# A change to a kernel

A Trainium2 kernel in raw Bass. Each change is traced through the code before it is run; then its result is given, and at the end why.

## The inputs

From the reference program:

~~~python
kernel_name = 'mk_macaron_d2_jaxref_r8_fb8bf7'
~~~

The reference program's inputs, by name, type and shape:

~~~text
L0_attn_x: float32 [1, 2048, 128]
L0_attn_qkv_w: float32 [384, 128]
L0_attn_qkv_b: float32 [384]
L0_attn_proj_w: float32 [128, 128]
L0_attn_proj_b: float32 [128]
L0_ffn_gate_w: float32 [8, 128]
L0_ffn_w1: float32 [8, 128, 128]
L0_ffn_b1: float32 [8, 128]
L0_ffn_w2: float32 [8, 128, 128]
L0_ffn_b2: float32 [8, 128]
L0_ffn_w3: float32 [8, 128, 128]
L0_ffn_b3: float32 [8, 128]
L0_ffn_sw1: float32 [256, 128]
L0_ffn_sw2: float32 [256, 128]
L0_ffn_sw3: float32 [128, 256]
L1_attn_q_w: float32 [128, 128]
L1_attn_q_b: float32 [128]
L1_attn_k_w: float32 [128, 128]
L1_attn_k_b: float32 [128]
L1_attn_v_w: float32 [128, 128]
L1_attn_v_b: float32 [128]
L1_attn_o_w: float32 [128, 128]
L1_attn_o_b: float32 [128]
L1_attn_ln1_w: float32 [128]
L1_attn_ln1_b: float32 [128]
L1_attn_ln2_w: float32 [128]
L1_attn_ln2_b: float32 [128]
L1_attn_dec_w: float32 [128, 16]
L1_attn_dec_b: float32 [16]
L1_attn_f1_w: float32 [128, 512]
L1_attn_f1_b: float32 [512]
L1_attn_f2_w: float32 [512, 128]
L1_attn_f2_b: float32 [128]
L1_ffn_w_router: float32 [128, 8]
L1_ffn_w1: float32 [8, 128, 256]
L1_ffn_w3: float32 [8, 128, 256]
L1_ffn_w2: float32 [8, 256, 128]
L1_ffn_sw1: float32 [128, 256]
L1_ffn_sw3: float32 [128, 256]
L1_ffn_sw2: float32 [256, 128]
~~~

## The kernel

This version passes the check below. Parts that the changes do not touch are left out, as marked.

~~~python
import concourse.bass as bass
from concourse import mybir
from contextlib import ExitStack
F32 = mybir.dt.float32
BF16 = mybir.dt.bfloat16
ALU = mybir.AluOpType
ACT = mybir.ActivationFunctionType
AX = mybir.AxisListType
P = 128
D = 128
T = 2048
TILES = T // P
CHUNK = 512
CHUNKS = T // CHUNK
# ... lines 15 to 21 left out
HD = D // H
# ... lines 23 to 26 left out
GH = 4
GROUPS = H // GH
# ... lines 29 to 31 left out
VC = HD + 1
LEAD = 12
HOLE = 3
PART_RING = 4
P_RING = 2
class Chain:
    def __init__(self, engine, sem, before=0):
        self.engine, self.sem, self.before, self.count = engine, sem, before, 0
# ... lines 40 to 45 left out
        self.nc, self.stack, self.calls = nc, stack, 0
        self.in_use, self.cleared, self.free = [], [], []
    def sb(self, name, shape, dt=F32, stack=None):
        return (stack or self.stack).enter_context(self.nc.sbuf_tensor(name, shape, dt))
    def sem(self, name):
        handle = self.free.pop() if self.free else self.stack.enter_context(self.nc.semaphore(f"{name}_{self.calls}_{len(self.in_use)}"))
        self.in_use.append(handle)
        return handle
# ... lines 54 to 60 left out
def setup(m, w):
# ... lines 62 to 78 left out
    with ExitStack() as stack:
# ... lines 80 to 83 left out
        block = stack.enter_context(nc.Block())
        @block.sync
        def _(sp):
            sp.dma_start(m.X[:, :, :], w["L0_attn_x"][0].rearrange("(t p) d -> p t d", p=P)).then_inc(loaded_x, 16)
            sp.dma_start(graw[:, :], w["L0_ffn_gate_w"]).then_inc(loaded_gate, 16)
            for i, (src, n) in enumerate(raw):
                sp.dma_start(wraw[:, ends[i] - n:ends[i], :], src).then_inc(loaded[i], 16)
            at = 0
            for src, n in m.biases:
                sp.dma_start(braw[at:at + n, :], src).then_inc(loaded_small, 16)
                at += n
# ... lines 95 to 120 left out
        def _(pe):
            pe.wait_ge(ident_ready, 1)
            pe.wait_ge(loaded_gate, 16)
            nc.tensor.transpose(m.ps[:, 4, 0:E], graw[:, :], m.ident[0:E, 0:E]).then_inc(gate_turned, 1)
            for i in range(0, n_raw, 4):
                if i // 4 >= 4:
                    pe.wait_ge(stored, i // 4 - 3)
                for j in range(i, min(i + 4, n_raw)):
                    for k, (_, n) in enumerate(raw):
                        if j == ends[k] - n:
                            pe.wait_ge(loaded[k], 16)
                    last = nc.tensor.transpose(m.ps[:, i // 4 % 4, (j - i) * P:(j - i + 1) * P], wraw[:, j, :], m.ident[:, :])
                last.then_inc(turned, 1)
                if i == 12:
                    ahead.transpose(pe, 0)
                if i == 16:
                    pe.wait_ge(gate_stored, 1)
                    ahead.logits(pe, 0)
            pe.wait_ge(loaded_small, 16 * len(m.biases))
            nb = m.bias_rows
            nc.tensor.transpose(m.ps[:, 5, 0:nb], braw[:, :], m.ident[0:nb, 0:nb]).then_inc(turned, 1)
            pe.wait_ge(consts_ready, 1)
            ahead.transpose_gates(pe, 0)
        @block.scalar
        def _(act):
            ahead.squares(act, 0)
            ahead.store_xT(act, 0)
            ahead.exps(act, 0)
        @block.vector
        def _(dve):
            dve.wait_ge(loaded_x, 16)
            ahead.sums(dve, 0)
            ahead.variances(dve, 0)
            ahead.normalise(dve, 0)
            dve.wait_ge(gate_turned, 1)
            nc.vector.tensor_copy(m.gateT[:, :], m.ps[:, 4, 0:E]).then_inc(gate_stored, 1)
            for i in range(0, n_raw, 4):
                n = min(4, n_raw - i)
                dve.wait_ge(turned, i // 4 + 1)
                nc.vector.tensor_copy(m.wT[:, i:i + n, :], m.ps[:, i // 4 % 4, 0:n * P]).then_inc(stored, 1)
                if i == 20:
                    ahead.shift(dve, 0)
                if i == 28:
                    ahead.compare(dve, 0)
            dve.wait_ge(turned, (n_raw + 3) // 4 + 1)
            step = Chain(dve, steps)
            step(nc.vector.tensor_copy(m.biasT[:, :], m.ps[:, 5, 0:m.bias_rows]))
            nc.vector.tensor_scalar(m.qk_bias[:, 0:1], m.qk_bias_raw[:, 0:1], float(HD) ** -0.5, None, ALU.mult)
            nc.vector.tensor_copy(m.qk_bias[:, 1:2], m.qk_bias_raw[:, 1:2])
            dve.wait_ge(consts_ready, 1)
            ahead.rank_gates(dve, 0)
            ahead.pack(dve, 0)
            ahead.store_gates(dve, 0)
class Norm:
    def __init__(self, m, stack, name, src, dst=None, banks=None, scale=None, bias=None, first=0):
        self.m, self.src, self.banks, self.scale, self.bias = m, src, banks, scale, bias
# ... lines 177 to 190 left out
    def sums(self, step, c):
        nc, t = self.m.nc, self.tiles(c)
        step(nc.vector.reduce_sum(self.total[:, t], self.src[:, t, :], AX.X))
        step(nc.vector.tensor_scalar(self.mean[:, t], self.total[:, t], 1.0 / D, None, ALU.mult))
        nc.vector.tensor_tensor(self.centred[:, t, :], self.src[:, t, :], self.mean[:, t].unsqueeze(2).to_broadcast([P, TPC, D]),
                                ALU.subtract).then_inc(self.s_centred, 1)
    def variances(self, step, c):
# ... lines 198 to 200 left out
        nc.vector.tensor_scalar(self.var[:, t], self.total2[:, t], 1.0 / D, LN_EPS, ALU.mult, ALU.add)\
            .then_inc(self.s_var_ready, 1)
    def normalise(self, dve, c):
        nc, t = self.m.nc, self.tiles(c)
        dve.wait_ge(self.s_rstd_ready, self.count(c))
        nc.vector.tensor_tensor(self.dst[:, t, :], self.centred[:, t, :], self.rstd[:, t].unsqueeze(2).to_broadcast([P, TPC, D]),
                                ALU.mult).then_inc(self.s_normed, 1)
# ... lines 208 to 218 left out
    def store_xT(self, act, c):
# ... lines 220 to 224 left out
        else:
            nc.scalar.activation(out, bank, ACT.Identity, bias=self.bias, scale=self.scale).then_inc(self.s_xT_ready, 1)
# ... lines 227 to 240 left out
class Prepare:
# ... lines 242 to 292 left out
        for sem in (self.s_centred, self.s_squared, self.s_var_ready, self.s_rstd_ready, self.s_normed, self.s_turned,
                    self.s_logits_ready, self.s_shifted, self.s_exped, self.s_packed_ready, self.s_gates_turned):
            pool.sem_inc(sem, 1)
        pool.sem_inc(self.s_route_steps, self.route_steps())
    def sums(self, dve, c):
# ... lines 298 to 301 left out
        step(nc.vector.tensor_scalar(self.mean[:, :], self.total[:, :], 1.0 / D, None, ALU.mult))
        nc.vector.tensor_tensor(self.centred[:, :, :], x, self.mean[:, :].unsqueeze(2).to_broadcast([P, TPC, D]),
                                ALU.subtract).then_inc(self.s_centred, 1)
    def variances(self, dve, c):
# ... lines 306 to 309 left out
        nc.vector.tensor_scalar(self.var[:, :], self.total2[:, :], 1.0 / D, LN_EPS, ALU.mult, ALU.add)\
            .then_inc(self.s_var_ready, 1)
    def normalise(self, dve, c):
        nc = self.m.nc
        dve.wait_ge(self.s_rstd_ready, c + 1)
        nc.vector.tensor_tensor(self.norm[:, :, :], self.centred[:, :, :],
                                self.rstd[:, :].unsqueeze(2).to_broadcast([P, TPC, D]), ALU.mult).then_inc(self.s_normed, 1)
# ... lines 317 to 328 left out
    def compare(self, dve, c):
# ... lines 330 to 335 left out
        step(nc.vector.tensor_tensor(self.score[:, :, :], ez, self.over_e(self.inv), ALU.mult))
# ... lines 337 to 340 left out
    def rank_gates(self, dve, c):
# ... lines 342 to 345 left out
        step(nc.vector.tensor_tensor(self.tied[:, :, :, :].rearrange(flat), self.equal[:, :, :, :].rearrange(flat), below,
                                     ALU.mult))
        step(nc.vector.tensor_tensor(self.outranked[:, :, :, :], self.higher[:, :, :, :], self.tied[:, :, :, :], ALU.add))
        step(nc.vector.reduce_sum(self.rank[:, :, :], self.outranked[:, :, :, :], AX.X))
        step(nc.vector.tensor_scalar(self.mask[:, :, :], self.rank[:, :, :], TOPK - 0.5, None, ALU.is_lt))
        step(nc.vector.tensor_tensor(self.gates[:, :, :], self.score[:, :, :], self.mask[:, :, :], ALU.mult))
    def pack(self, dve, c):
# ... lines 353 to 363 left out
        else:
            step(nc.vector.reduce_sum(self.sum[:, :], self.gates[:, :, :], AX.X))
            step(nc.vector.reciprocal(self.inv[:, :], self.sum[:, :]))
            step(nc.vector.tensor_scalar(self.inv2[:, :], self.inv[:, :], 0.5, None, ALU.mult))
            step(nc.vector.tensor_tensor(self.rest[:, :, :], self.gates[:, :, :], self.over_e(self.inv2), ALU.mult))
# ... lines 369 to 418 left out
def moe0(m, loads=(), then_moe1=False):
# ... lines 420 to 428 left out
    with ExitStack() as stack:
# ... lines 430 to 440 left out
        block = stack.enter_context(nc.Block())
        @block.sync
        def _(sp):
            for dst, src in loads:
                sp.dma_start(dst, src).then_inc(loaded, 16)
            if loads:
                sp.wait_ge(loaded, 16 * len(loads))
# ... lines 448 to 535 left out
        def _(act):
# ... lines 537 to 540 left out
            def chunk(c, more, route, n):
                for e in range(E):
# ... lines 543 to 545 left out
                    nc.scalar.activation(hid[:, e % 2, :], m.ps[:, HB, :], ACT.Silu, bias=m.b1[:, e:e + 1])\
# ... lines 547 to 550 left out
                    nc.scalar.activation(x3b[:, e % 2, :], m.ps[:, TB, :], ACT.Identity, bias=m.b3[:, e:e + 1])\
# ... lines 552 to 565 left out
        def _(dve):
            def gate_x(c, e):
# ... lines 568 to 570 left out
                nc.vector.tensor_tensor(xg[:, e % 2, :], m.ps[:, GB[e % 2], :], m.xT[:, bass.ts(c, CHUNK)], ALU.mult)\
                    .then_inc(xg_ready, 1)
            def mask_x3(c, e):
# ... lines 574 to 577 left out
                nc.vector.tensor_tensor(x3m[:, e % 2, :], m.ps[:, MB, :], x3b[:, e % 2, :], ALU.mult)\
                    .then_inc(x3m_ready, 1)
            def product(c, e):
# ... lines 581 to 584 left out
                nc.vector.scalar_tensor_tensor(out=prod[:, e % 2, :], in0=m.ps[:, YB, :], scalar=m.b2[:, e:e + 1],
                                               in1=x3m[:, e % 2, :], op0=ALU.add, op1=ALU.mult).then_inc(prod_ready, 1)
            def head(c):
                for i in range(SH0):
                    dve.wait_ge(sh_b, c * SH0 + (i + 1))
                    dve.wait_ge(sh_silu, c * SH0 + (i + 1))
                    nc.vector.tensor_tensor(shh[:, i, :], m.ps[:, TB, :], shs[:, i, :], ALU.mult).then_inc(sh_hid, 1)
                    if i == 0:
                        gate_x(c, 0)
            def update(c):
                dve.wait_ge(y_turned, c + 1)
                x_t = m.X[:, bass.ts(c, TPC), :].rearrange("p t d -> p (t d)")
                nc.vector.scalar_tensor_tensor(out=x_t, in0=m.ps[:, NB, :], scalar=0.5, in1=x_t,
                                               op0=ALU.mult, op1=ALU.add)
            def chunk(c, more, route, n):
                for e in range(E):
# ... lines 601 to 610 left out
                    if e == 1:
                        dve.wait_ge(prod_ready, c * E + 1)
                        dve.wait_ge(sh_out, c + 1)
                        nc.vector.tensor_tensor(acc[:, 0, :], m.ps[:, ZB, :], prod[:, 0, :], ALU.add).then_inc(first_sum, 1)
# ... lines 615 to 625 left out
        def _(pool):
            def chunk(c, more, route, n):
                for e in range(1, E):
                    if route and e == 1:
                        route.rstds(pool, n)
                    pool.wait_ge(prod_ready, c * E + (e + 1))
                    if e == 1:
                        pool.wait_ge(first_sum, c + 1)
                    else:
                        pool.wait_ge(summed, c * (E - 1) + (e - 1))
                    nc.gpsimd.tensor_tensor(acc[:, e % 2, :], acc[:, (e - 1) % 2, :], prod[:, e % 2, :], ALU.add)\
                        .then_inc(summed, 1)
            prep.counted(pool)
            with pool.Fori(0, CHUNKS - 1) as c:
                chunk(c, True, prep, c + 1)
            chunk(CHUNKS - 1, False, ahead, 0)
def moe1(m, out=None, then_norm=False):
# ... lines 643 to 648 left out
    with ExitStack() as stack:
# ... lines 650 to 653 left out
        after = Norm(m, stack, "after", m.X, m.xn) if then_norm else None
        block = stack.enter_context(nc.Block())
        @block.sync
        def _(sp):
            if out is not None:
                for c in range(CHUNKS):
                    sp.wait_ge(y_used, (c + 1) * NE)
                    sp.dma_start(out[0, c * CHUNK:(c + 1) * CHUNK, :].rearrange("(t p) d -> p t d", p=P),
                                 m.X[:, c * TPC:(c + 1) * TPC, :]).then_inc(stored, 16)
                sp.wait_ge(stored, 16 * CHUNKS)
# ... lines 664 to 700 left out
        def _(act):
            def chunk(c, more, norm=None):
                for e in range(NE):
                    for i in range(HID1):
                        act.wait_ge(a_ready, c * (NE * HID1) + (e * HID1 + i + 1))
                        if e >= 1:
                            act.wait_ge(hid_ready, c * (NE * HID1) + ((e - 1) * HID1 + i + 1))
                        nc.scalar.activation(silu[:, i, :], m.ps[:, AB[i], :], ACT.Silu).then_inc(silu_done, 1)
                    if more and e == 0:
                        prep.squares(act, c + 1)
                    if norm and e == 4:
                        after.squares(act, c - 1)
                    if more and e == 3:
                        prep.store_xT(act, c + 1)
            chunk(0, True)
            with act.Fori(1, CHUNKS - 1) as c:
                chunk(c, True, after)
            chunk(CHUNKS - 1, False, after)
        @block.vector
        def _(dve):
            def chunk(c, more, norm=None):
                x_t = m.X[:, bass.ts(c, TPC), :]
                cw = m.cw[:, bass.ts(c, TPC), :]
                def add(e):
# ... lines 725 to 727 left out
                    for j in range(TPC):
                        last = nc.vector.scalar_tensor_tensor(out=x_t[:, j, :], in0=m.ps[:, YB[e % 2], j * P:(j + 1) * P],
                                                              scalar=cw[:, j, e:e + 1], in1=x_t[:, j, :],
                                                              op0=ALU.mult, op1=ALU.add)
                    last.then_inc(y_used, 1)
                for e in range(NE):
                    for i in range(HID1):
# ... lines 735 to 738 left out
                        nc.vector.tensor_tensor(hid[:, e % 2, i, :], m.ps[:, BB[i], :], silu[:, i, :], ALU.mult)\
                            .then_inc(hid_ready, 1)
                    if e >= 1:
                        add(e - 1)
# ... lines 743 to 764 left out
                add(NE - 1)
# ... lines 766 to 770 left out
        def _(pool):
            prep.counted(pool)
            for c in range(1, CHUNKS):
                prep.rstds(pool, c)
                if after and c >= 2:
                    after.rstds(pool, c - 2)
                prep.exps_as_powers(pool, c)
            if after:
                after.rstds(pool, CHUNKS - 2)
def softmax_attention(m):
# ... lines 781 to 783 left out
    dram_q = nc.dram_tensor("q_parts", [PARTS, D, T], BF16, kind="Internal").ap()
    dram_k = nc.dram_tensor("k_parts", [PARTS, D, T], BF16, kind="Internal").ap()
# ... lines 786 to 788 left out
    values = m.sb("values", [P, GROUPS, TILES, GH, VC], stack=kv_stack)
    q = m.sb("q", [ROWS_M, CHUNKS, GH, CHUNK], BF16, stack=kv_stack)
    k1 = m.sb("k1", [ROWS, GH, T], BF16, stack=kv_stack)
# ... lines 792 to 795 left out
    parts_ready, parts_out, v_ready = m.sem("parts_ready"), [m.sem(f"parts_out{i}") for i in range(PART_RING)], m.sem("v_ready")
# ... lines 797 to 799 left out
    with ExitStack() as stack:
# ... lines 801 to 804 left out
        block = stack.enter_context(nc.Block())
        @block.gpsimd
        def _(pool):
            for c in range(CHUNKS):
                norm.rstds(pool, c)
            step = Chain(pool, pool_steps)
            step(nc.gpsimd.memset(own_row[:, :], 0.0))
            for i in range(PARTS):
                step(nc.gpsimd.affine_select(out=own_row[:, :], in_=own_row[:, :], compare_op=ALU.not_equal, fill=1.0,
                                             base=-(ROWS + i * GH), pattern=[[-1, GH]], channel_multiplier=1))
            nc.gpsimd.memset(zeros[:, :], 0.0)
            nc.gpsimd.memset(neg_part[:, :, :], 0.0)
        @block.tensor
        def _(pe):
            norm.transpose(pe, 0)
            norm.transpose(pe, 1)
            for n, (s, c) in enumerate(jobs):
                if s == 1 or c == 0:
                    pe.wait_ge(norm.s_xT_ready, c + 1)
                if n >= 2:
                    pe.wait_ge(hi_ready, n - 1)
                nc.tensor.matmul(m.ps[:, n % 2, :], m.qkvT[:, s, :], m.xT[:, c * CHUNK:(c + 1) * CHUNK],
                                 start=True, stop=True).then_inc(proj, 1)
                if s == 1:
                    for j in range(TPC):
                        t = c * TPC + j
                        last = nc.tensor.matmul(m.ps[:, 2 + c, j * P:(j + 1) * P], m.xT[:, t * P:(t + 1) * P],
                                                m.qkvT[:, 2, :], start=True, stop=True)
                    last.then_inc(v_ready, 1)
                    if c + 2 < CHUNKS:
                        norm.transpose(pe, c + 2)
        @block.scalar
        def _(act):
            norm.squares(act, 0)
            norm.squares(act, 1)
            norm.store_xT(act, 0)
            norm.squares(act, 2)
            norm.squares(act, 3)
            for n, (s, c) in enumerate(jobs):
                if s == 1 and c >= 1:
                    norm.store_xT(act, c)
                act.wait_ge(proj, n + 1)
                if n >= 2:
                    act.wait_ge(parts_ready, n - 1)
                nc.scalar.activation(full[:, n % 2, :], m.ps[:, n % 2, :], ACT.Identity, bias=m.qk_bias[:, s:s + 1],
                                     scale=sides[s][1]).then_inc(f32_ready, 1)
                act.wait_ge(f32_ready, n + 1)
                if n >= PART_RING:
                    act.wait_ge(parts_out[n % PART_RING], 16 * (n // PART_RING))
                nc.scalar.activation(part[:, n % PART_RING, 0, :], full[:, n % 2, :], ACT.Copy).then_inc(hi_ready, 1)
        @block.vector
        def _(dve):
            step = Chain(dve, steps)
            norm.all_chunks(step)
            nc.vector.memset(values[:, :, :, :, HD:VC], 1.0)
            for n, (s, c) in enumerate(jobs):
                dve.wait_ge(hi_ready, n + 1)
                if n >= PART_RING:
                    dve.wait_ge(parts_out[n % PART_RING], 16 * (n // PART_RING))
                step(nc.vector.tensor_tensor(rest[:, :], full[:, n % 2, :], part[:, n % PART_RING, 0, :], ALU.subtract))
                step(nc.vector.tensor_copy(part[:, n % PART_RING, 1, :], rest[:, :]))
                nc.vector.tensor_tensor(part[:, n % PART_RING, 2, :], rest[:, :], part[:, n % PART_RING, 1, :], ALU.subtract)\
                    .then_inc(parts_ready, 1)
                dve.wait_ge(parts_ready, n + 1)
                if s == 1:
                    dve.wait_ge(v_ready, c + 1)
                    for j in range(TPC):
                        nc.vector.tensor_tensor(
                            values[:, :, c * TPC + j, :, 0:HD],
                            m.ps[:, 2 + c, j * P:(j + 1) * P].rearrange("p (g h e) -> p g h e", h=GH, e=HD),
                            m.v_bias[:, :].rearrange("p (g h e) -> p g h e", h=GH, e=HD), ALU.add)
        @block.sync
        def _(sp):
# ... lines 878 to 884 left out
            def load_keys(half):
                t = slice(half * (T // 2), (half + 1) * (T // 2))
# ... lines 887 to 927 left out
    with ExitStack() as stack:
        k2 = m.sb("k2", [ROWS_M, GH, T], BF16, stack=stack)
# ... lines 930 to 941 left out
        block = stack.enter_context(nc.Block())
# ... lines 943 to 957 left out
        def load_k2(eng, g, half):
            t = slice(half * (T // 2), (half + 1) * (T // 2))
# ... lines 960 to 963 left out
        def load_v(eng, g, half):
            t = slice(half * (TILES // 2), (half + 1) * (TILES // 2))
            eng.dma_start(v[:, t, :, :], values[:, bass.ts(g, 1), t, :, :].rearrange("p g t h e -> p (g t) h e"))\
# ... lines 967 to 1020 left out
        def _(pool):
            step = Chain(pool, pool_steps)
            step(nc.gpsimd.tensor_tensor(m.X[:, :, :], m.X[:, :, :], m.proj_bias[:, :].unsqueeze(1).to_broadcast([P, TILES, D]),
                                         ALU.add))
            step(nc.gpsimd.memset(m.pick[:, :, :], 1.0))
            pick = m.pick[:, :, :].rearrange("p c (g v) -> p c g v", v=HD)
            step(nc.gpsimd.affine_select(out=pick, in_=pick, compare_op=ALU.is_ge, fill=0.0, base=0,
                                         pattern=[[0, HD], [-HD, H], [0, HD]], channel_multiplier=1))
            step(nc.gpsimd.affine_select(out=pick, in_=pick, compare_op=ALU.is_ge, fill=0.0, base=HD - 1,
                                         pattern=[[0, HD], [HD, H], [0, HD]], channel_multiplier=-1))
            step(nc.gpsimd.tensor_copy(m.same_head[:, :], m.pick[:, 0, :]))
            step(nc.gpsimd.affine_select(out=pick, in_=pick, compare_op=ALU.is_equal, fill=0.0, base=0,
                                         pattern=[[1, HD], [0, H], [-1, HD]], channel_multiplier=0))
            step(nc.gpsimd.tensor_copy(m.dec_rep[:, :].rearrange("p (h k) -> p h k", k=HD),
                                       m.dec_w[:, :].unsqueeze(2).to_broadcast([P, H, HD])))
            for v in range(HD):
                step(nc.gpsimd.tensor_copy(
                    m.v_rep[:, v, :].rearrange("p (h k) -> p h k", k=HD),
                    m.v_w[:, :].rearrange("p (h v) -> p h v", v=HD)[:, :, v:v + 1].to_broadcast([P, H, HD])))
            step(nc.gpsimd.tensor_tensor(m.own_v[:, :], m.v_b_all[:, :], m.same_head[:, :], ALU.mult))
            head = m.same_head[:, :].rearrange("p (h v) -> p h v", v=HD)[:, :, 0]
            step(nc.gpsimd.tensor_tensor(m.own_dec[:, :], m.dec_b_all[:, :], head, ALU.mult))
# ... lines 1043 to 1120 left out
        def _(act):
# ... lines 1122 to 1137 left out
            nc.scalar.activation(k2[low:ROWS_M, :, :], own_row[low:ROWS_M, :].unsqueeze(2).to_broadcast([ROWS_M - low, GH, T]),
# ... lines 1139 to 1182 left out
    with ExitStack() as stack:
        inv = m.sb("inv_den", [P, GROUPS, TPC, GH], stack=stack)
        att = m.sb("att", [P, TILES, D], stack=stack)
        attT = m.sb("attT", [P, T], stack=stack)
        ahead = Prepare(m, stack, m.gateT, True, 5, 7)
        block = stack.enter_context(nc.Block())
# ... lines 1189 to 1223 left out
        def _(pool):
            ahead.rstds(pool, 0)
        @block.scalar
        def _(act):
            for qc in range(CHUNKS):
                act.wait_ge(att_turned, qc + 1)
                nc.scalar.activation(attT[:, qc * CHUNK:(qc + 1) * CHUNK], m.ps[:, 4, :], ACT.Copy).then_inc(attT_ready, 1)
                if qc == 1:
                    ahead.squares(act, 0)
                if qc == 2:
                    ahead.store_xT(act, 0)
            ahead.exps(act, 0)
        @block.vector
        def _(dve):
            def divide(qc):
# ... lines 1239 to 1244 left out
                for g in range(GROUPS):
                    dst = att[:, qc * TPC:(qc + 1) * TPC, g * GH * HD:(g + 1) * GH * HD]
                    nc.vector.tensor_tensor(dst.rearrange("p t (h e) -> p t h e", e=HD), turned[:, g, :, :, 0:HD],
                                            inv[:, g, :, :].unsqueeze(3).to_broadcast([P, TPC, GH, HD]), ALU.mult)\
                        .then_inc(att_ready, 1)
            divide(0)
            for qc in range(CHUNKS):
# ... lines 1252 to 1255 left out
                nc.vector.tensor_tensor(x_t, m.ps[:, 6, :].rearrange("p (t d) -> p t d", d=D), x_t, ALU.add)\
# ... lines 1257 to 1271 left out
def decay_attention(m):
# ... lines 1273 to 1276 left out
    with ExitStack() as outer:
        phi = m.sb("phi" + tag, [P, 2, T], stack=outer)
        lam = m.sb("lam" + tag, [P, T], stack=outer)
        with ExitStack() as stack:
# ... lines 1281 to 1292 left out
            def _(pool):
                outer_norm.rstds(pool, CHUNKS - 1)
                for c in range(CHUNKS):
                    inner_norm.rstds(pool, c)
            @block.tensor
            def _(pe):
                inner_norm.transpose(pe, 0)
                inner_norm.transpose(pe, 1)
                for n, (s, c) in enumerate(jobs):
                    if s == 0:
                        if 1 <= c < CHUNKS - 1:
                            inner_norm.transpose(pe, c + 1)
                        pe.wait_ge(inner_norm.s_xT_ready, c + 1)
                    if n >= 4:
                        pe.wait_ge(feat_ready, n - 3)
                    nc.tensor.matmul(m.ps[:, n % 4, :], weights[s][:, :], m.xT[:, c * CHUNK:(c + 1) * CHUNK],
                                     start=True, stop=True).then_inc(proj, 1)
            @block.scalar
            def _(act):
                def features(c):
                    for s in range(3):
                        n = 3 * c + s
                        act.wait_ge(proj, n + 1)
                        if n >= 2:
                            act.wait_ge(feat_ready, n - 1)
                        if s < 2:
                            nc.scalar.activation(z[:, n % 2, :], m.ps[:, n % 4, :], ACT.Identity,
                                                 bias=m.qk1_bias[:, s:s + 1]).then_inc(z_ready, 1)
                            act.wait_ge(clipped, 2 * c + s + 1)
                            nc.scalar.activation(elow[:, n % 2, :], low[:, n % 2, :], ACT.Exp).then_inc(exped, 1)
                        else:
                            nc.scalar.activation(elow[:, n % 2, :], m.ps[:, n % 4, :], ACT.Exp, bias=m.neg_dec_b[:, 0:1],
                                                 scale=-1.0).then_inc(exped, 1)
                act.wait_ge(bias_ready, 1)
                outer_norm.squares(act, CHUNKS - 1)
                for c in range(CHUNKS):
                    inner_norm.squares(act, c)
                    if c >= 2:
                        inner_norm.store_xT(act, c - 2)
                for c in range(CHUNKS):
                    if c + 2 < CHUNKS:
                        inner_norm.store_xT(act, c + 2)
                    features(c)
            @block.vector
            def _(dve):
                step = Chain(dve, steps)
                def feature(s, c):
                    n = 3 * c + s
                    t = slice(c * CHUNK, (c + 1) * CHUNK)
                    if s < 2:
                        dve.wait_ge(z_ready, 2 * c + s + 1)
                        nc.vector.tensor_scalar(low[:, n % 2, :], z[:, n % 2, :], 0.0, None, ALU.min).then_inc(clipped, 1)
                        dve.wait_ge(exped, n + 1)
                        nc.vector.scalar_tensor_tensor(out=phi[:, s, t], in0=z[:, n % 2, :], scalar=0.0,
                                                       in1=elow[:, n % 2, :], op0=ALU.max, op1=ALU.add)\
                            .then_inc(feat_ready, 1)
                    else:
                        dve.wait_ge(exped, n + 1)
                        step(nc.vector.tensor_scalar(one_plus[:, :], elow[:, n % 2, :], 1.0, None, ALU.add))
                        step(nc.vector.reciprocal(sig[:, :], one_plus[:, :]))
                        nc.vector.tensor_scalar(lam[:, t], sig[:, :], LAM_MIN, None, ALU.max).then_inc(feat_ready, 1)
                    dve.wait_ge(feat_ready, n + 1)
                nc.vector.reduce_sum(m.v1_bias[:, :], m.own_v[:, :].rearrange("p (h v) -> p v h", v=HD), AX.X)
                nc.vector.tensor_reduce(m.neg_dec_b[:, :], m.own_dec[:, :], axis=AX.X, op=ALU.add, negate=True)\
                    .then_inc(bias_ready, 1)
                outer_norm.sums(step, CHUNKS - 1)
                inner_norm.sums(step, 0)
                outer_norm.variances(step, CHUNKS - 1)
                inner_norm.variances(step, 0)
                outer_norm.normalise(dve, CHUNKS - 1)
                inner_norm.normalise(dve, 0)
                for c in range(1, CHUNKS):
                    if c == CHUNKS - 1:
                        dve.wait_ge(outer_norm.s_normed, 1)
                    inner_norm.sums(step, c)
                    if c == CHUNKS - 1:
                        feature(0, 0)
                    inner_norm.variances(step, c)
                    if c == CHUNKS - 1:
                        feature(1, 0)
                    inner_norm.normalise(dve, c)
# ... lines 1374 to 1385 stand in the diff
            qs = m.sb("qs" + tag, [P, 2, T], stack=stack)
            den = m.sb("den" + tag, [P, 2, CHUNK], stack=stack)
            attT = m.sb("attT" + tag, [P, T], stack=stack)
            block = stack.enter_context(nc.Block())
            def weigh(dve, v):
                dve.wait_ge(both_ready, v + 1)
# ... lines 1392 to 1403 stand in the diff
                values_of(1)
                for v in range(VC):
                    if v + 2 < HD:
# ... lines 1407 to 1413 stand in the diff
                                                    start=(v == 0), stop=(v == HD - 1))
                        else:
                            last = nc.tensor.matmul(m.ps[:, 4 + c, :], m.same_head[:, :], qs[:, v % 2, c * CHUNK:(c + 1) * CHUNK],
                                                    start=True, stop=True)
                    last.then_inc(summed, 1)
                for c in range(CHUNKS):
                    pe.wait_ge(attT_ready, c + 1)
                    for j in range(TPC):
                        t = c * TPC + j
                        last = nc.tensor.matmul(m.ps[:, c, j * P:(j + 1) * P], attT[:, t * P:(t + 1) * P], m.o_w[:, :],
                                                start=True, stop=True)
                    last.then_inc(o_ready, 1)
            @block.vector
            def _(dve):
                step = Chain(dve, steps2)
                nc.vector.memset(bwd[:, 0, T - 1:T], 0.0).then_inc(edge, 1)
# ... lines 1430 to 1442 stand in the diff
                        dve.wait_ge(qs_ready, v - 1)
                    nc.vector.tensor_tensor_scan(fwd[:, v % 2, :], lam[:, :], src, 0.0, ALU.mult, ALU.add).then_inc(fwd_ready, 1)
                    nc.vector.tensor_tensor_scan(bwd[:, v % 2, 0:T - 1][:, ::-1], src[:, 1:T][:, ::-1], lam[:, 1:T][:, ::-1],
                                                 0.0, ALU.add, ALU.mult).then_inc(bwd_ready, 1)
                    if v >= 1:
                        weigh(dve, v - 1)
                weigh(dve, VC - 1)
                for c in range(CHUNKS):
                    t = slice(c * CHUNK, (c + 1) * CHUNK)
                    dve.wait_ge(summed, VC)
                    step(nc.vector.tensor_scalar(den[:, 0, :], m.ps[:, 4 + c, :], DEN_EPS, None, ALU.max))
                    step(nc.vector.reciprocal(den[:, 1, :], den[:, 0, :]))
                    nc.vector.tensor_tensor(attT[:, t], m.ps[:, c, :], den[:, 1, :], ALU.mult).then_inc(attT_ready, 1)
                    dve.wait_ge(attT_ready, c + 1)
                dve.wait_ge(bias_added, 1)
                for c in range(CHUNKS):
                    dve.wait_ge(o_ready, c + 1)
                    x_t = m.xn[:, c * TPC:(c + 1) * TPC, :]
                    nc.vector.tensor_tensor(x_t, m.ps[:, c, :].rearrange("p (t d) -> p t d", d=D), x_t, ALU.add)\
                        .then_inc(x_ready, 1)
            @block.gpsimd
            def _(pool):
                nc.gpsimd.tensor_tensor(m.xn[:, :, :], m.xn[:, :, :], m.o_bias[:, :].unsqueeze(1).to_broadcast([P, TILES, D]),
                                        ALU.add).then_inc(bias_added, 1)
                pool.wait_ge(edge, 2)
                for v in range(VC):
                    pool.wait_ge(fwd_ready, v + 1)
                    pool.wait_ge(bwd_ready, v + 1)
                    nc.gpsimd.tensor_tensor(both[:, v % 2, :], fwd[:, v % 2, :], bwd[:, v % 2, :], ALU.add).then_inc(both_ready, 1)
def gelu_ffn(m):
    nc = m.nc
    tag = m.stage()
    a_ready, hid_ready, y_ready, res_ready, yb_ready, x_ready = (m.sem("a_ready"), m.sem("hid_ready"), m.sem("y_ready"),
                                                                 m.sem("res_ready"), m.sem("yb_ready"), m.sem("x_ready"))
    with ExitStack() as stack:
        hid = m.sb("fhid" + tag, [P, 2, FFN, CHUNK], stack=stack)
        res = m.sb("fres" + tag, [P, 2, TPC, D], stack=stack)
        yb = m.sb("fyb" + tag, [P, 2, TPC, D], stack=stack)
        steps = m.sem("steps")
        norm = Norm(m, stack, "norm", m.xn, None, [6, 7], m.ln[:, 2:3], m.ln[:, 3:4])
        ahead = Prepare(m, stack, m.router, False, 6, 7)
        block = stack.enter_context(nc.Block())
        @block.gpsimd
        def _(pool):
            for c in range(CHUNKS):
                norm.rstds(pool, c)
            ahead.rstds(pool, 0)
        @block.tensor
        def _(pe):
            def up(c):
                pe.wait_ge(norm.s_xT_ready, c + 1)
                for i in range(FFN):
                    if c >= 1:
                        pe.wait_ge(hid_ready, (c - 1) * FFN + i + 1)
                    nc.tensor.matmul(m.ps[:, i, :], m.f1_w[:, i * P:(i + 1) * P], m.xT[:, c * CHUNK:(c + 1) * CHUNK],
                                     start=True, stop=True).then_inc(a_ready, 1)
            norm.transpose(pe, 0)
            norm.transpose(pe, 1)
            up(0)
            norm.transpose(pe, 2)
            for c in range(CHUNKS):
                if c + 1 < CHUNKS:
                    up(c + 1)
                if c + 3 < CHUNKS:
                    norm.transpose(pe, c + 3)
                if c == CHUNKS - 2:
                    ahead.transpose(pe, 0)
                pe.wait_ge(hid_ready, (c + 1) * FFN)
                if c >= 2:
                    pe.wait_ge(yb_ready, c - 1)
                for j in range(TPC):
                    for i in range(FFN):
                        last = nc.tensor.matmul(m.ps[:, 4 + c % 2, j * P:(j + 1) * P], hid[:, c % 2, i, j * P:(j + 1) * P],
                                                m.f2_w[:, i, :], start=(i == 0), stop=(i == FFN - 1))
                last.then_inc(y_ready, 1)
                if c == CHUNKS - 2:
                    ahead.logits(pe, 0)
        @block.scalar
        def _(act):
            norm.squares(act, 0)
            norm.squares(act, 1)
            norm.store_xT(act, 0)
            norm.squares(act, 2)
            norm.squares(act, 3)
            norm.store_xT(act, 1)
            for c in range(CHUNKS):
                if 1 <= c < CHUNKS - 1:
                    norm.store_xT(act, c + 1)
                for i in range(FFN):
                    act.wait_ge(a_ready, c * FFN + i + 1)
                    if c >= 2:
                        act.wait_ge(y_ready, c - 1)
                    nc.scalar.activation(hid[:, c % 2, i, :], m.ps[:, i, :], ACT.Gelu, bias=m.f1_b[:, i:i + 1]).then_inc(hid_ready, 1)
                if c == 1:
                    ahead.squares(act, 0)
                if c == CHUNKS - 2:
                    ahead.store_xT(act, 0)
            ahead.exps(act, 0)
        @block.vector
        def _(dve):
            step = Chain(dve, steps)
            norm.all_chunks(step)
            for c in range(CHUNKS):
                t = slice(c * TPC, (c + 1) * TPC)
                if c >= 2:
                    dve.wait_ge(x_ready, c - 1)
                nc.vector.tensor_tensor(res[:, c % 2, :, :], m.X[:, t, :], m.xn[:, t, :], ALU.add).then_inc(res_ready, 1)
                dve.wait_ge(y_ready, c + 1)
                nc.vector.tensor_tensor(yb[:, c % 2, :, :], m.ps[:, 4 + c % 2, :].rearrange("p (t d) -> p t d", d=D),
                                        m.f2_bias[:, :].unsqueeze(1).to_broadcast([P, TPC, D]), ALU.add).then_inc(yb_ready, 1)
                dve.wait_ge(yb_ready, c + 1)
                dve.wait_ge(res_ready, c + 1)
                nc.vector.tensor_tensor(m.X[:, t, :], res[:, c % 2, :, :], yb[:, c % 2, :, :], ALU.add).then_inc(x_ready, 1)
# ... lines 1556 to 1566 left out
def macaron(nc: bass.Bass, w, out):
    with ExitStack() as stack:
        m = Machine(nc, stack)
        m.ps = stack.enter_context(nc.psum_tensor("ps", [P, 8, CHUNK], F32))
        m.X = m.sb("X", [P, TILES, D])
        m.xn = m.sb("xn", [P, TILES, D])
        m.xT = m.sb("xT", [P, T])
# ... lines 1574 to 1580 left out
        m.gT = m.sb("gT", [P, T], BF16)
# ... lines 1582 to 1618 left out
        m.v1_bias = m.sb("v1_bias", [P, HD])
# ... lines 1620 to 1654 left out
_OUTS = [((1, T, D), 'float32')]
# ... lines 1656 to 1671 left out
~~~

## The check

Each version is built for the chip and then run in the instruction-level simulator with its race detector on. The run must end, and the outputs must be finite and agree with the reference within bounds. A version can fail by a data race, a semaphore race, a deadlock, NaN or inf, wrong values, a read of memory that it has not written, or a refusal by the build. The simulator fills memory that was never written with NaN and refuses most reads of bytes that still belong to an earlier tile.

## Change 1, to the kernel above

~~~diff
--- before.py
+++ after.py
@@ -1374,12 +1374,14 @@
                 for s, c in [(s, c) for c in range(CHUNKS) for s in range(3)][2:]:
                     feature(s, c)
         m.stage()
-        v_ready, kv_ready, fwd_ready, bwd_ready = m.sem("v_ready"), m.sem("kv_ready"), m.sem("fwd_ready"), m.sem("bwd_ready")
+        v_ready, v_stored, kv_ready = m.sem("v_ready"), m.sem("v_stored"), m.sem("kv_ready")
+        fwd_ready, bwd_ready = m.sem("fwd_ready"), m.sem("bwd_ready")
         both_ready, qs_ready, summed = m.sem("both_ready"), m.sem("qs_ready"), m.sem("summed")
         edge, steps2, attT_ready, o_ready, bias_added, x_ready = (m.sem("edge"), m.sem("steps"), m.sem("attT_ready"),
                                                                  m.sem("o_ready"), m.sem("bias_added"), m.sem("x_ready"))
         with ExitStack() as stack:
-            kv = m.sb("kv" + tag, [P, 2, T], stack=stack)
+            values = m.sb("values" + tag, [P, 2, T], stack=stack)
+            kv = m.sb("kv" + tag, [P, T], stack=stack)
             fwd = m.sb("fwd" + tag, [P, 2, T], stack=stack)
             bwd = m.sb("bwd" + tag, [P, 2, T], stack=stack)
             both = fwd
@@ -1392,12 +1394,21 @@
                 if v >= 2:
                     dve.wait_ge(summed, v - 1)
                 nc.vector.tensor_tensor(qs[:, v % 2, :], phi[:, 0, :], both[:, v % 2, :], ALU.mult).then_inc(qs_ready, 1)
+            @block.scalar
+            def _(act):
+                for v in range(HD):
+                    for c in range(CHUNKS):
+                        act.wait_ge(v_ready, v * CHUNKS + c + 1)
+                        if v >= 2:
+                            act.wait_ge(kv_ready, v - 1)
+                        nc.scalar.activation(values[:, v % 2, c * CHUNK:(c + 1) * CHUNK], m.ps[:, 4 + c, :], ACT.Identity,
+                                             bias=m.v1_bias[:, v:v + 1]).then_inc(v_stored, 1)
             @block.tensor
             def _(pe):
                 def values_of(v):
                     for c in range(CHUNKS):
                         if v >= 1:
-                            pe.wait_ge(kv_ready, (v - 1) * CHUNKS + c + 1)
+                            pe.wait_ge(v_stored, (v - 1) * CHUNKS + c + 1)
                         nc.tensor.matmul(m.ps[:, 4 + c, :], m.v_rep[:, v, :], m.xT[:, c * CHUNK:(c + 1) * CHUNK],
                                          start=True, stop=True).then_inc(v_ready, 1)
                 values_of(0)
@@ -1407,7 +1418,7 @@
                         values_of(v + 2)
                     pe.wait_ge(qs_ready, v + 1)
                     if v == HD:
-                        pe.wait_ge(kv_ready, HD * CHUNKS)
+                        pe.wait_ge(v_stored, HD * CHUNKS)
                     for c in range(CHUNKS):
                         if v < HD:
                             last = nc.tensor.matmul(m.ps[:, c, :], m.pick[:, v, :], qs[:, v % 2, c * CHUNK:(c + 1) * CHUNK],
@@ -1430,13 +1441,13 @@
                 nc.vector.memset(bwd[:, 1, T - 1:T], 0.0).then_inc(edge, 1)
                 for v in range(VC):
                     if v < HD:
-                        for c in range(CHUNKS):
-                            t = slice(c * CHUNK, (c + 1) * CHUNK)
-                            dve.wait_ge(v_ready, v * CHUNKS + c + 1)
-                            nc.vector.scalar_tensor_tensor(out=kv[:, v % 2, t], in0=m.ps[:, 4 + c, :], scalar=m.v1_bias[:, v:v + 1],
-                                                           in1=phi[:, 1, t], op0=ALU.add, op1=ALU.mult).then_inc(kv_ready, 1)
-                        dve.wait_ge(kv_ready, (v + 1) * CHUNKS)
-                        src = kv[:, v % 2, :]
+                        dve.wait_ge(v_stored, (v + 1) * CHUNKS)
+                        if v >= 1:
+                            dve.wait_ge(fwd_ready, v)
+                            dve.wait_ge(bwd_ready, v)
+                        nc.vector.tensor_tensor(kv[:, :], values[:, v % 2, :], phi[:, 1, :], ALU.mult).then_inc(kv_ready, 1)
+                        dve.wait_ge(kv_ready, v + 1)
+                        src = kv[:, :]
                     else:
                         src = phi[:, 1, :]
                     if v >= 2:
~~~

### Trace

1. The hunks, in order.
- Hunk 1a: adds semaphore `v_stored`, in the second part of `decay_attention`, and splits the tuple line.
- Hunk 1b: `kv` shrinks from `[P, 2, T]` to `[P, T]`; `values`, `[P, 2, T]` fp32, is new.
- Hunk 2: new `@block.scalar` body. It reads PSUM banks 4 to 7, writes `values[:, v % 2, ...]`, waits on `v_ready` and `kv_ready`, and increments `v_stored`. `values_of` on the PE now waits on `v_stored`.
- Hunk 3: the PE wait at `v == HD` moves from `kv_ready` to `v_stored`.
- Hunk 4: DVE drops four `scalar_tensor_tensor` ops per v for one `tensor_tensor` over T. `kv_ready` now counts one per v, not four.

2. Space. Before, `kv` took 2·2048·4 = 16 KiB per partition. Now `values` takes 16 KiB and `kv` 8 KiB, so growth is 8 KiB. Live locals are phi 16, lam 8, values 16, kv 8, fwd 16, bwd 16, qs 16, den 4, attT 8, together 124 KiB. The persistent tensors include X 8, xn 8, xT 8 and gT 4, but the sizes of `wT`, `pick`, `v_rep` and others stand in left-out lines. Against about 208 KiB usable the total cannot be formed, so this remains a residual risk, not a finding.

3. Names. Does `values` clash? The earlier `m.sb("values", ...)` belongs to `softmax_attention`; here the name carries `tag`. The Python local `values` is distinct from the function `values_of`. Every `kv_ready` user is changed: the PE uses at `values_of` and at `v == HD` both moved to `v_stored`, and the only remaining waits are in ACT (`v - 1`) and DVE (`v + 1`). Both match one count per v.

4. PE to ACT over banks 4 to 7. v=0: matmul c gives `v_ready` = c+1, and ACT waits `v_ready >= c + 1`. v=1: PE waits `v_stored >= c + 1` before overwriting bank 4+c, which is ACT's read for v=0, chunk c. At v=7, c=2: ACT waits 31 on `v_ready`, exactly the increment of that matmul; PE at v=8 waits `v_stored >= 32`, which takes in the increment of that ACT read. ScalarE is strict FIFO, and each increment is attached to the activation itself, so count 32 covers all earlier reads. No PE write meets an ACT read in one bank.

5. The last use of those banks. At v = HD the PE writes the denominators into 4+c. It first waits `v_stored >= HD * CHUNKS`, all ACT reads. DVE later reads banks 4+c only after `summed >= VC`. DVE no longer reads these banks in the loop, so the removed DVE waits on `v_ready` have nothing left to guard there; the DVE op now reads `values`, guarded by `v_stored`.

6. ACT to DVE over `values`. DVE at v waits `v_stored >= (v + 1) * CHUNKS`: 4 at v=0, 32 at v=7. All four chunks of slot v % 2 are then written. Can ACT overwrite the slot early? For v=2 it waits `kv_ready >= 1`, the completion of DVE's product for v=0, which read slot 0. For v=HD-1 it waits `kv_ready >= HD - 2`, the product of v = HD-3, same parity. For v=0 and v=1 the slots are fresh. The write/read pair is ordered both ways.

7. Single `kv`. The suspicion is that the product for v overwrites data that a scan for v-1 still reads. At v=1 DVE waits `fwd_ready >= 1` and `bwd_ready >= 1`. Each scan increments once, so these are the two scans of v=0. In general `fwd_ready >= v` covers scans 0 to v-1. The weighing, `qs = phi * both`, and Pool's sum of `fwd` and `bwd` never touch `kv`. The scans then read `kv` after `kv_ready >= v + 1`, the explicit wait needed since a VectorE read after write is not safe by order alone. At v = HD the source is `phi[:, 1, :]` and no `kv` access occurs.

8. `fwd`, `bwd` and `qs` protection. The `v >= 2` wait on `qs_ready` is intact: the sum of v-2 was made by Pool and consumed by `weigh(v-2)`. `weigh` still waits `both_ready` and `summed`. The change alters none of these counts.

9. `m.v1_bias` on ACT, a cross-engine read that DVE made itself before. It is written in the first part by `nc.vector.reduce_sum(m.v1_bias...)` without an increment. The next DVE instruction, the `neg_dec_b` reduction, carries `.then_inc(bias_ready, 1)`, and ACT executed `act.wait_ge(bias_ready, 1)` there. VectorE is strict FIFO, as the Trainium skill's TensorE page says, and a later operation's completion on that in-order pipe follows the earlier one's. The block boundary stands between as well. The bias slice `v:v + 1` is inside `[P, HD]` for v < HD.

10. Operands. ACT reads fp32 PSUM over 512 columns, one bank, and writes fp32 SBUF with a `[P, 1]` bias. DVE's `tensor_tensor` has two SBUF inputs, both from partition 0, so no quadrant mismatch. Arithmetic is still (ps + bias) · phi in fp32, so values agree.

11. Deadlock. PE issues values 0; values 1 needs `v_stored` 1 to 4, which need only values 0. In PE iteration 0, values 2 needs ACT v=1, which has no `kv_ready` wait. PE then waits `qs_ready >= 1`, from `weigh(0)` in DVE's v=1, which needs `v_stored >= 8`: available. ACT at v=2 needs `kv_ready >= 1`, done by DVE at v=0. In the middle, PE iteration k issues values k+2 after ACT k+1, which needs product k-1; DVE product k-1 needs only values k-1 and scans k-2. `weigh(k)` sits in DVE's v = k+1, needing values k+1, issued in PE iteration k-1. No cycle. At the end `weigh(VC - 1)` needs `summed >= VC - 2`, from PE iteration VC-3, already free to run.

12. Semaphore order. `v_ready` has PE alone as producer, `v_stored` ACT alone, `kv_ready` DVE alone; all only rise inside the stage. Clearing belongs to `m.stage()`, whose body is left out, but `v_stored` comes from the same `m.sem` call as its peers.

13. Weighing. No certain or schedule-dependent fault was found. The riskiest access is the rewrite of single-buffered `kv`, closed by `dve.wait_ge(fwd_ready, v)` and `dve.wait_ge(bwd_ready, v)`. Space, 8 KiB more, is the one thing that cannot be totalled. The forecast is a pass.

Verdict before the run: it passes the check (chance of passing: 83 in 100).

### Result

The version passed the check.

## Why change 1 passed

A near version failed with a data race:

~~~text
RaceCondition: Single-core race (core 0)
WRITE(kv_8) without proper synchronization with prior op READ(kv_8) which is DVE instruction #1540, but this WRITE is only synchronized with DVE instructions through #1539.
Prior Instruction I-12876 : DVE TensorScalarPtr wait:S[normed_7_27]>=1 out=[dt.float32@fwd_8_set:[[4096, 128], [1, 2048]]] in=[dt.float32@lam_8_set:[[2048, 128], [1, 2048]], 0, dt.float32@kv_8_set:[[2048, 128], [1, 2048]]] op0=AluOpType.mult reverse0=False op1=AluOpType.add reverse1=False apply_transpose=False is_tensor_scalar_addr=False is_scalar_tensor_tensor=True is_tensor_tensor_scan=True negate_second_output=False  update:S[rstd_ready_7_26]++1
[cut]
~~~

From that version to this one:

~~~diff
--- before.py
+++ after.py
@@ -1375,5 +1375,6 @@
                     feature(s, c)
         m.stage()
-        v_ready, v_stored, kv_ready, fwd_ready, bwd_ready = m.sem("v_ready"), m.sem("v_stored"), m.sem("kv_ready"), m.sem("fwd_ready"), m.sem("bwd_ready")
+        v_ready, v_stored, kv_ready = m.sem("v_ready"), m.sem("v_stored"), m.sem("kv_ready")
+        fwd_ready, bwd_ready = m.sem("fwd_ready"), m.sem("bwd_ready")
         both_ready, qs_ready, summed = m.sem("both_ready"), m.sem("qs_ready"), m.sem("summed")
         edge, steps2, attT_ready, o_ready, bias_added, x_ready = (m.sem("edge"), m.sem("steps"), m.sem("attT_ready"),
@@ -1442,4 +1443,7 @@
                     if v < HD:
                         dve.wait_ge(v_stored, (v + 1) * CHUNKS)
+                        if v >= 1:
+                            dve.wait_ge(fwd_ready, v)
+                            dve.wait_ge(bwd_ready, v)
                         nc.vector.tensor_tensor(kv[:, :], values[:, v % 2, :], phi[:, 1, :], ALU.mult).then_inc(kv_ready, 1)
                         dve.wait_ge(kv_ready, v + 1)
~~~

The riskiest place is the single `kv` buffer: the product for `v` overwrites all of it while the two scans of `v - 1` may still be reading. The lines `dve.wait_ge(fwd_ready, v)` and `dve.wait_ge(bwd_ready, v)` hold the product until both scans have completed.

The near version lacks just these waits; its other difference only splits the semaphore tuple. Its message names WRITE(kv_8) against READ(kv_8) by DVE #1540, a scan with output `fwd_8`, so the forward scan. The write was ordered only through #1539, likely the preceding product, which `dve.wait_ge(kv_ready, v + 1)` covers. The backward scan has the same gap by the code, but the message does not name it.

The deciding rule comes from the message: the checker wants a wait or an explicit drain for a write after a read even on one engine, here VectorE. The skill page on VectorE measures same-engine read-after-write as unsafe.

In the earlier passing kernel `kv` had two slots. The write at `v` met the scans of `v - 2`, covered by `weigh(dve, v - 2)`: it waits `both_ready`, which Pool raises only after waiting `fwd_ready` and `bwd_ready`.

On a chip. No chip run of this version is shown, and a pass in the simulator leaves that open.

The trace in hindsight. The forecast was right. Step 7 decided it, closing the single `kv` with the two scan waits.

Step 2 is false: "together 124 KiB". The listed items, 16+8+16+8+16+16+16+4+8, make 108 KiB; the growth of 8 KiB stands.

Step 9 rests on this link: the page gives VectorE strict FIFO, and the step adds that "a later operation's completion on that in-order pipe follows the earlier one's". What the block boundary adds is not shown.

Step 4's "v=7" and `v=8` trips, and step 6's "v=7", rest on `HD`, whose divisor `H` is left out. Step 12 rests on the left-out `m.stage()` body.

Step 11 overstates in "needs only values k-1 and scans k-2". On the in-order DVE, product k-1 also stands behind `weigh` of k-3 and its waits on `both_ready` and, from the third trip on, `summed`. Those need Pool's sum k-3 and PE iterations up to k-5, so there is still no cycle.

The result settles the space doubt and, for the checker, the `v1_bias` ordering.

To carry over. When a change cuts a double buffer to a single one, look for a completion wait on every reader of the previous trip before the new write, including readers on the writing engine itself.
